# A change to a kernel

A Trainium2 kernel in raw Bass. Each change is traced through the code before it is run; then its result is given, and at the end why.

## The inputs

From the reference program:

~~~python
kernel_name = 'mk_seq_postln_d1_jaxref_r4_29c227'
~~~

The reference program's inputs, by name, type and shape:

~~~text
L0_attn_encodings: float32 [8, 512, 256]
L0_attn_attn_W: float32 [256, 768]
L0_attn_attn_b: float32 [768]
L0_attn_out_W: float32 [256, 256]
L0_attn_out_b: float32 [256]
L0_ffn_integration_weight: float32 [256]
L0_ffn_mu: float32 [256]
L0_ffn_router_w1: float32 [256, 64]
L0_ffn_router_b1: float32 [64]
L0_ffn_router_w2: float32 [64, 8]
L0_ffn_router_b2: float32 [8]
L0_ffn_halt_w1: float32 [256, 64]
L0_ffn_halt_b1: float32 [64]
L0_ffn_halt_w2: float32 [64, 1]
L0_ffn_halt_b2: float32 [1]
L0_ffn_expert_w1: float32 [8, 512, 64]
L0_ffn_expert_b1: float32 [8, 64]
L0_ffn_expert_w2: float32 [8, 64, 768]
L0_ffn_expert_b2: float32 [8, 768]
L0_ffn_shared_w1: float32 [512, 64]
L0_ffn_shared_b1: float32 [64]
L0_ffn_shared_w2: float32 [64, 768]
L0_ffn_shared_b2: float32 [768]
L0_ffn_shared_weight: float32 []
L0_ffn_refine_w1: float32 [256, 512]
L0_ffn_refine_b1: float32 [512]
L0_ffn_refine_w2: float32 [512, 256]
L0_ffn_refine_b2: float32 [256]
~~~

## The kernel

This version passes the check below. Parts that the changes do not touch are left out, as marked.

~~~python
from contextlib import ExitStack
from concourse import mybir
from concourse.bass import IndirectOffsetOnAxis, ds
ALU = mybir.AluOpType
ACT = mybir.ActivationFunctionType
AX = mybir.AxisListType
F32 = mybir.dt.float32
BF16 = mybir.dt.bfloat16
F16 = mybir.dt.float16
U32 = mybir.dt.uint32
P = 128
SEQS = 8
TOK = 512
NT = TOK // P
D = 256
# ... lines 16 to 25 left out
E = 8
HID = 64
CTRL = 3 * D
RH = 2 * D
RC = RH // P
# ... lines 31 to 33 left out
    def __init__(self, per_round, rnd, before=0):
        self.before, self.per_round, self.n = rnd * per_round + before, per_round, 0
# ... lines 36 to 44 left out
def variance(dve, nc, step, steps, res, n, var_ready, eps=EPS):
    v = nc.vector
    for t in range(NT):
        last = v.bn_stats(n["stats"][:, t, :], res[:, t, :])
# ... lines 49 to 52 left out
        last = v.bn_aggr(n["mv"][:, t, :], n["stats"][:, t, :])
# ... lines 54 to 56 left out
def reciprocal_root(dve, nc, step, steps, n, rstd_raw, rnd):
    v, y, tmp = nc.vector, n["rstd"][:], n["tmp"][:]
# ... lines 59 to 76 left out
        last = nc.vector.tensor_scalar(out[:, t, :], res[:, t, :], n["mv"][:, t, 0:1], n["rstd"][:, t:t + 1],
                                       ALU.subtract, ALU.mult)
    return last
def attention(nc, encodings, attn_W, attn_b, out_W, out_b, parts_dram, normed_dram):
    with ExitStack() as ctx:
# ... lines 82 to 84 left out
        def sem(name, start=0):
            s = ctx.enter_context(nc.semaphore(name))
            if start:
                primed.append((s, start))
            return s
# ... lines 90 to 98 left out
        one = sb("one", [1, 2], F32)
# ... lines 100 to 118 left out
        res = sb("res", [P, NT, D], F32)
        norm = norm_buffers(sb, "att")
        normed = sb("normed", [P, NT, D], F32)
        weights_in = sem("weights_in")
        const_step = sem("const_step")
        consts = sem("consts")
        bias_ps = sem("bias_ps")
        bias_ok = sem("bias_ok")
        x_full = [sem(f"x_full{p}") for p in range(2)]
# ... lines 128 to 146 left out
        res_ready = sem("res_ready")
# ... lines 148 to 186 left out
        x_dram = encodings.rearrange("s (t p) d -> s p t d", p=P)
# ... lines 188 to 269 left out
        def _(pool):
# ... lines 271 to 300 left out
            def residual(b, p, nth):
                pool.wait_ge(x_full[p], 16 * (nth + 1))
                if not (isinstance(b, int) and b < 2):
                    pool.wait_ge(res_ready, b - 1)
                g.tensor_tensor(xo[p][:], x_in[p][:], bias_o[:].unsqueeze(1).to_broadcast([P, NT, D]),
                                ALU.add).then_inc(x_added, 1)
# ... lines 307 to 401 left out
        def _(dve):
# ... lines 403 to 473 left out
            def residual(st):
                dve.wait_ge(x_added, st.b)
                for u in range(2):
                    src, free = filled(st, f"o{u}")
                    v.tensor_tensor(res[:, 2 * u:2 * u + 2, :], src.rearrange("p (t d) -> p t d", d=D),
                                    xo[1 - st.p][:, 2 * u:2 * u + 2, :], ALU.add).then_inc(free, 1)
                for u in range(2):
                    bank, use = st.spot(f"o{u}")
                    dve.wait_ge(main_freed[bank], use + 1 + 1)
                v.memset(norm["tmp"][:], 0.0).then_inc(res_ready, 1)
# ... lines 484 to 528 left out
        def _(pe):
            t_ = nc.tensor
            pe.wait_ge(consts, 1)
# ... lines 532 to 550 left out
            def turn_x(st):
                pe.wait_ge(x_full[st.p], 16 * (st.half + 2))
# ... lines 553 to 653 left out
            def step(st, more):
# ... lines 655 to 658 left out
                for pair in range(PAIRS):
                    for u in range(BLOCKS):
                        dst, done = ring(st, f"e{pair}{u}")
                        fill(by_key, p, pair, u, dst,
                             (0, ((1, slice(0, 3 * P)), (3, slice(3 * P, TOK))), 2)).then_inc(done, 1)
# ... lines 664 to 690 left out
def experts(nc, w, normed_dram, out):
    with ExitStack() as ctx:
        def sb(name, shape, dt):
            return ctx.enter_context(nc.sbuf_tensor(name, shape, dt))
        def sem(name):
            return ctx.enter_context(nc.semaphore(name))
        GROUPS = SEQS
        TILES = GROUPS * NT
        QUADS = 18
# ... lines 700 to 706 stand in the diff
        xv_dram = nc.dram_tensor("xv_dram", [TILES * P, 2 * D], F32).ap()
        b2_dram = nc.dram_tensor("b2_dram", [3, E + 1, CTRL], F16).ap()
        b1_dram = nc.dram_tensor("b1_dram", [3, E * HID], F16).ap()
        rf_dram = nc.dram_tensor("rf_dram", [P, 4 * KC * RH], F16).ap()
        ps = ctx.enter_context(nc.psum_tensor("exp_ps", [P, 8, 512], F32))
        RINGS = 4
        def slot_ps(n):
            return ps[:, RINGS + 2 * (n % 2):RINGS + 2 * (n % 2) + 2, :].rearrange("p a n -> p (a n)")
        xs = sb("xs", [P, TILES, XW], F32)
        vs = sb("vs", [P, TILES, D], F32)
# ... lines 717 to 720 left out
        wrh = sb("wrh", [P, KC, P], F32)
        wrh_hl = sb("wrh_hl", [P, 2, KC, P], F16)
        w2rh = sb("w2rh", [P, E + 1], F32)
# ... lines 724 to 726 left out
        before = sb("before", [P, P], F16)
# ... lines 728 to 731 left out
        b2rh = sb("b2rh", [P, E + 1], F32)
# ... lines 733 to 762 left out
        norm = norm_buffers(sb, "exp")
        ct_flat = ct[:].rearrange("p b t n -> p (b t n)")
        rb_flat = rb[:].rearrange("p b t n -> p (b t n)")
        xg_flat = xg[:]
        def view(flat, at, a, n):
            return flat[:, at:at + a * n].rearrange("p (a n) -> p a n", a=a)
        W1_COLS = (E + 1) * HID
        vs_flat = vs[:].rearrange("p t d -> p (t d)")
        w2_32 = view(vs_flat, 2048, E, CTRL)
        w1_32 = view(ct_flat, 0, 2 * KC, W1_COLS)
        w2s_32 = ct_flat[:, 2304:2304 + CTRL]
        rf1_32 = view(rb_flat, 0, KC, RH)
        rf2_32 = view(rb_flat, KC * RH, RC, D)
# ... lines 776 to 798 stand in the diff
        gp = ct_flat.bitcast(F16)[:, 0:2 * RC * TOK].rearrange("p (a c n) -> p a c n", a=2, c=RC)
        gr32 = view(ct_flat, 2048, RC, TOK)
        iw = ct_flat[:, 4096:4096 + D]
        rf_b2 = ct_flat[:, 4096 + D:4096 + 2 * D]
        res = view(rb_flat, 0, NT, D)
        x1b = [view(rb_flat, 1024 * (1 + i), NT, D) for i in range(2)]
        final = view(rb_flat, 3072, NT, D)
        early_in = sem("early_in")
        late_in = sem("late_in")
        const_step = sem("e_const_step")
        consts = sem("e_consts")
# ... lines 810 to 820 left out
        rf_in = sem("rf_in")
# ... lines 822 to 825 left out
        x_full = [sem(f"e_x_full{g}") for g in range(GROUPS)]
        xm_ready = sem("xm_ready")
# ... lines 828 to 830 left out
        ctrl_freed = [sem(f"ctrl_freed{s}") for s in range(2)]
        hi_done = sem("hi_done")
        h_ready = sem("h_ready")
        dve_step = sem("dve_step")
        gates_ready = sem("gates_ready")
        gates_done = sem("gates_done")
        onehot_ready = sem("onehot_ready")
# ... lines 838 to 845 stand in the diff
        pool_step = sem("pool_step")
        mul_done = sem("mul_done")
        ew_done = sem("ew_done")
# ... lines 849 to 865 stand in the diff
            return n < W_B or W_S2 <= n < W_D
        def it_of(n):
            return 1 if n < W_S2 else 2
        def uses(n):
            return 2 * n if n <= W_S2 else 2 * W_S2 + 4 * (n - W_S2)
# ... lines 871 to 882 left out
        for q in range(QUADS):
            FILLS += [f"dx{q}_{c}" for c in range(2 * KC)] + [f"dh{q}"]
        for g in range(GROUPS):
            FILLS += [f"ex{g}_{c}" for c in range(KC)] + [f"eh{g}_{c}" for c in range(RC)]
        NTH = {name: n for n, name in enumerate(FILLS)}
        XTH = {name: n for n, name in enumerate(f for f in FILLS if f[1] == "x")}
        block = ctx.enter_context(nc.Block())
        x_dram = normed_dram.rearrange("s (t p) d -> s p t d", p=P)
# ... lines 891 to 912 stand in the diff
                load(cols_raw[HID:P, 0:1], w["halt_b1"].unsqueeze(1), early_in)
# ... lines 914 to 935 stand in the diff
            sync.wait_ge(consts, 2)
            sync.wait_ge(bias_split, 2)
            sync.dma_start(b2_dram.rearrange("a e n -> e a n"), b2_split).then_inc(rows_out, 16)
            sync.dma_start(b1_dram.unsqueeze(0), b1_split).then_inc(rows_out, 16)
            sync.wait_ge(rows_out, 32)
            for part in range(3):
                load(w2_low[HID + part:HID + part + 1, :].rearrange("p (e n) -> p e n", n=CTRL),
                     b2_dram[part].unsqueeze(0), rows_in)
                for r in range(2):
                    load(b1_parts[part:part + 1, :].rearrange("p (e r h) -> p e r h", r=2, h=HID)[:, :, r, :],
                         b1_dram[part].rearrange("(e h) -> e h", h=HID).unsqueeze(0), rows_in)
            sync.wait_ge(rf_ready, 2)
# ... lines 948 to 969 stand in the diff
                tiles = slice(g * NT, (g + 1) * NT)
                sync.dma_start(xv[g][:, :, 0:D], xs[:, tiles, 0:D]).then_inc(xv_stored[g], 16)
                sync.dma_start(xv[g][:, :, D:], vs[:, tiles, :]).then_inc(xv_stored[g], 16)
            for q in range(QUADS):
                store_results(W_D + q, rs2_dram, q, D)
            sync.wait_ge(rf_stored, 32)
            load(rf_flat, rf_dram, rf_in)
            for i in range(2):
                sync.wait_ge(rs_stored[i], 16 * stores_before(EWS, i))
# ... lines 979 to 989 left out
        def _(pool):
            steps = Steps(0, 0)
            g_ = nc.gpsimd
            def then():
                pool.wait_ge(const_step, steps.next())
            g_.memset(w2rh[:], 0.0).then_inc(consts, 1)
            g_.memset(ident[:], 1.0).then_inc(const_step, 1)
            then()
            g_.affine_select(out=ident[:], in_=ident[:], compare_op=ALU.is_equal, fill=0.0,
                             base=0, pattern=[[-1, P]], channel_multiplier=1).then_inc(const_step, 1)
            then()
            g_.memset(zeros[:], 0.0).then_inc(zeros_ready, 1)
            g_.memset(half[:], 0.5).then_inc(const_step, 1)
            then()
            g_.memset(w2_low[:], 0.0).then_inc(const_step, 1)
            then()
            g_.memset(b1_parts[:], 0.0).then_inc(const_step, 1)
            then()
            g_.memset(h_h1[:], 1.0).then_inc(const_step, 1)
# ... lines 1009 to 1014 stand in the diff
                    channel_multiplier=1).then_inc(consts, 1)
            def center(g):
                pool.wait_ge(x_full[g], 16)
                tile = xs[:, g * NT:(g + 1) * NT, 0:D]
                g_.tensor_tensor(tile, tile, mu[:].unsqueeze(1).to_broadcast([P, NT, D]),
                                 ALU.subtract).then_inc(xm_ready, 1)
# ... lines 1021 to 1027 stand in the diff
            g_.affine_select(out=before[:], in_=before[:], compare_op=ALU.is_ge, fill=0.0,
                             base=-1, pattern=[[1, P]], channel_multiplier=-1).then_inc(const_step, 1)
            then()
            for e in range(E):
                g_.memset(numbers[:, e:e + 1], float(e)).then_inc(const_step, 1)
                then()
            g_.iota(steps128[:], [[P, TILES]], base=0, channel_multiplier=0,
                    allow_small_or_imprecise_dtypes=True).then_inc(const_step, 1)
            then()
            g_.iota(tile_no[:], [[1, SLOTS]], base=0, channel_multiplier=0,
                    allow_small_or_imprecise_dtypes=True).then_inc(const_step, 1)
            then()
            g_.memset(gate_one[:], 1.0).then_inc(consts, 1)
# ... lines 1041 to 1043 left out
            pool.wait_ge(pads_zero, 16 * QUADS)
            for t in range(TILES):
                for k in range(2):
                    g_.indirect_dma_start(xs_dram, IndirectOffsetOnAxis(pos[:, 2 * t + k:2 * t + k + 1], 0),
                                          xs[:, t, :], None).then_inc(scattered[t // NT], 16)
            def products(n, x):
# ... lines 1050 to 1053 left out
                g_.tensor_tensor(m, m, b, ALU.subtract).then_inc(pool_step, 1)
                pool.wait_ge(pool_step, n - W_B + 1)
                g_.tensor_tensor(m, m, x, ALU.mult).then_inc(mul_done, 1)
            for q in range(QUADS):
                products(W_B + q, xg_it1(q)[:, :, 0:D])
            def gather1(t):
                if t >= CBS:
                    pool.wait_ge(comb_done, t - CBS + 1)
                for k in range(2):
                    g_.indirect_dma_start(cb1(t)[:, k, :], None, rs1_dram,
                                          IndirectOffsetOnAxis(pos[:, 2 * t + k:2 * t + k + 1], 0)
                                          ).then_inc(cb_full[t % CBS], 16)
            pool.wait_ge(ew_done, W_S2)
# ... lines 1067 to 1069 left out
                gather1(t)
            for g in range(GROUPS):
                for t in range((g + 2) * NT, min((g + 3) * NT, TILES)):
# ... lines 1073 to 1115 stand in the diff
            s.preload_act_table_set("gelu_and_others")
            act.wait_ge(early_in, 16 * EARLY)
            s.activation(gate_t[:], gate_in[:], ACT.Tanh, scale=0.5).then_inc(gate_ready, 1)
            s.copy(wrh_hl[:, 0], wrh[:]).then_inc(w1_high, 1)
            act.wait_ge(w1_scaled, 1)
            for r in range(2):
                last = s.copy(w1[:, 0, :, :, r, :], w1_32.rearrange("p c (e h) -> p c e h", h=HID))
# ... lines 1123 to 1146 left out
            casts("r", 0, KC, True)
            for g in range(GROUPS):
                gelu_router(f"rr{g}", f"rl{g - 1}" if g else None)
# ... lines 1150 to 1156 stand in the diff
            act.wait_ge(gates_ready, 1)
            s.activation(gates_t[:], gates[:], ACT.Tanh, scale=0.5).then_inc(gates_done, 1)
            def tanhs(n):
                par, it = n % 2, it_of(n)
                if n >= 2:
                    act.wait_ge(ew_done, n - 2 + 1)
# ... lines 1163 to 1166 left out
                for u in range(uses(n), uses(n + 1)):
                    act.wait_ge(ctrl_filled[u % 2], u // 2 + 1)
                    i = u - uses(n)
                    if it == 1:
# ... lines 1171 to 1174 left out
                        s.activation(rb[:, par, 2 * i:2 * i + 2, D:], raw[:, :, 0:D],
                                     ACT.Relu).then_inc(ctrl_freed[u % 2], 1)
                    else:
# ... lines 1178 to 1181 left out
                        s.activation(rb[:, par, i, D:], raw[:, D:2 * D], ACT.Relu).then_inc(ctrl_freed[u % 2], 1)
# ... lines 1183 to 1227 left out
            def rstd(g):
                s.preload_act_table_set("natural_log_exp_and_others")
                rsqrt_guess(act, nc, norm, norm_sems, g)
                s.preload_act_table_set("gelu_and_others")
            act.wait_ge(ew_done, EWS)
            for g in range(GROUPS):
                casts("e", g, KC)
                if g:
                    act.wait_ge(ctrl_filled[(uses(EWS) + g - 1) % 2], (uses(EWS) + g - 1) // 2 + 1)
# ... lines 1237 to 1243 left out
        def _(dve):
            v = nc.vector
            chain = Steps(0, 0)
            def then():
                dve.wait_ge(dve_step, chain.next())
# ... lines 1249 to 1262 left out
            v.tensor_tensor(cols[:], src[:, 0:2 + RC], cols_raw[:], ALU.add).then_inc(free, 1)
            dve.wait_ge(gate_ready, 1)
            v.tensor_scalar(gate[:, 0:1], gate_t[:], 0.5, 0.5, ALU.mult, ALU.add)
            v.tensor_scalar(gate[:, 1:2], gate_t[:], -0.5, 0.5, ALU.mult, ALU.add).then_inc(cols_ready, 1)
# ... lines 1267 to 1273 left out
            def hidden(n, name, hl, h1):
                freed(name)
                v.tensor_copy(h1[0:HID, :], hl[0:HID, :])
                v.tensor_tensor(hl[HID:P, :], g32[HID:P, :], hl[HID:P, :], ALU.subtract).then_inc(h_ready, 1)
            def route(g):
                src, free = filled(f"rl{g}")
                tiles = slice(g * NT, (g + 1) * NT)
                v.tensor_tensor(logits[:, tiles, :], src[:, 0:NT * 16].rearrange("p (t c) -> p t c", t=NT)[:, :, 0:E + 1],
                                b2rh[:].unsqueeze(1).to_broadcast([P, NT, E + 1]), ALU.add).then_inc(free, 1)
# ... lines 1283 to 1285 left out
                last.then_inc(dve_step, 1)
                then()
                for t in range(g * NT, (g + 1) * NT):
# ... lines 1289 to 1302 stand in the diff
                                    w2_top[0:HID, 0:E * CTRL].rearrange("p (e n) -> p e n", n=CTRL), ALU.subtract)
# ... lines 1304 to 1313 stand in the diff
                    then()
                    v.tensor_copy(b2_split[:, 1, :], b2_32).then_inc(dve_step, 1)
                    then()
                    v.tensor_tensor(b2_split[:, 2, :], b2_32, b2_split[:, 1, :], ALU.subtract).then_inc(bias_split, 1)
                    v.tensor_copy(b1_split[:, 0, :], b1_32).then_inc(dve_step, 1)
                    then()
                    v.tensor_tensor(b1_32, b1_32, b1_split[:, 0, :], ALU.subtract).then_inc(dve_step, 1)
                    then()
# ... lines 1322 to 1329 stand in the diff
                    v.tensor_tensor(rf1_out[:, 1], rf1_32, rf1_out[:, 0], ALU.subtract).then_inc(rf_ready, 1)
                    v.tensor_tensor(rf2_out[:, 1], rf2_32, rf2_out[:, 0], ALU.subtract).then_inc(rf_ready, 1)
                hidden(g, f"rs{g}", hl_all[:, 2 * g, :], h1)
# ... lines 1333 to 1337 left out
            v.tensor_copy(top_f[:], top_at[:, :, 0:2]).then_inc(dve_step, 1)
            then()
            dve.wait_ge(consts, 3)
# ... lines 1341 to 1344 left out
            def stream_weights(tiles, it):
                n = tiles.stop - tiles.start
                v.tensor_scalar(halt[:, tiles], gates_t[:, tiles, 1], -0.025, -0.025, ALU.mult, ALU.add).then_inc(dve_step, 1)
                then()
                v.tensor_tensor(nwx[it][:, tiles, :], weights[:, tiles, :],
                                halt[:, tiles].unsqueeze(2).to_broadcast([P, n, STREAMS]), ALU.mult).then_inc(dve_step, 1)
# ... lines 1351 to 1353 left out
            v.tensor_scalar(weights[:, :, 2], gates_t[:, :, 0], -0.5, 0.5, ALU.mult, ALU.add).then_inc(dve_step, 1)
            then()
            v.tensor_scalar(weights[:, :, 1:3], weights[:, :, 1:3], gate[:, 1:2], None, ALU.mult)
            v.tensor_copy(weights[:, :, 0], gate[:, 0:1].to_broadcast([P, TILES])).then_inc(dve_step, 1)
# ... lines 1358 to 1365 left out
            while d < J:
                nxt = run[0] if prev is not run[0] else run[1]
                v.tensor_copy(nxt[:, :, 0:d], prev[:, :, 0:d])
                v.tensor_tensor(nxt[:, :, d:], prev[:, :, d:], prev[:, :, 0:J - d], ALU.add).then_inc(dve_step, 1)
# ... lines 1370 to 1373 left out
            v.tensor_tensor(over, count.unsqueeze(2).to_broadcast([P, E, TILES]),
                            steps128[:].unsqueeze(1).to_broadcast([P, E, TILES]), ALU.is_gt).then_inc(dve_step, 1)
            then()
            v.tensor_reduce(small[:, 0, :], over, AX.X, ALU.add).then_inc(dve_step, 1)
            then()
            src_row, d = 0, 1
            while d < E:
                v.tensor_copy(small[:, src_row + 1, 0:d], small[:, src_row, 0:d])
                v.tensor_tensor(small[:, src_row + 1, d:], small[:, src_row, d:], small[:, src_row, 0:E - d],
                                ALU.add).then_inc(dve_step, 1)
# ... lines 1384 to 1389 left out
            v.tensor_tensor(small[:, 5, :], ends, small[:, 0, :], ALU.subtract).then_inc(dve_step, 1)
# ... lines 1391 to 1393 left out
            v.tensor_scalar(small[:, 6, :], small[:, 5, :], float(P), None, ALU.mult).then_inc(dve_step, 1)
            then()
            v.tensor_scalar(tile_expert[:], slot_of, float(E - 1), None, ALU.min).then_inc(tiles_ready, 1)
            v.tensor_tensor(total, prev, total, ALU.subtract).then_inc(dve_step, 1)
            then()
            v.tensor_tensor(total, total, small[:, 6, :].unsqueeze(2).to_broadcast([P, E, J]), ALU.add).then_inc(dve_step, 1)
            then()
            src, free = filled("rank")
            v.tensor_tensor(run[0], src.rearrange("p (j e) -> p e j", e=E), total, ALU.add).then_inc(free, 1)
            freed("rank")
            mine = vs_flat[:, 512 * 2:512 * 3].rearrange("p (j e) -> p j e", e=E)
            v.tensor_tensor(mine, run[0].rearrange("p e j -> p j e"), onehot[:], ALU.mult).then_inc(dve_step, 1)
            then()
            pos_f = vs_flat[:, 512 * 7:512 * 7 + J]
            v.tensor_reduce(pos_f, mine, AX.X, ALU.add).then_inc(dve_step, 1)
# ... lines 1409 to 1416 left out
            def velocity(n, vel):
                par = n % 2
                a, gg, m = ct[:, par, :, 0:D], ct[:, par, :, 2 * D:], rb[:, par, :, D:]
                dve.wait_ge(mul_done, n - W_B + 1)
                v.scalar_tensor_tensor(a, a, 1.0, vel, ALU.add, ALU.mult).then_inc(dve_step, 1)
                then()
                v.scalar_tensor_tensor(m, a, -10.0, m, ALU.mult, ALU.add).then_inc(dve_step, 1)
                then()
                v.scalar_tensor_tensor(rb[:, par, :, 0:D], gg, 1.0, m, ALU.add, ALU.mult).then_inc(ew_done, 1)
            def first_velocity(n):
                par = n % 2
                m = rb[:, par, :, D:]
                if n < W_B:
                    tiles = slice((n - W_S1) * NT, (n - W_S1 + 1) * NT)
                    dve.wait_ge(ln_done, n + 1)
                    v.tensor_tensor(m, m, ct[:, par, :, 0:D], ALU.subtract).then_inc(dve_step, 1)
                    then()
                    v.tensor_tensor(m, m, xs[:, tiles, 0:D], ALU.mult).then_inc(dve_step, 1)
                    then()
                else:
                    dve.wait_ge(mul_done, n - W_B + 1)
                v.scalar_tensor_tensor(rb[:, par, :, 0:D], ct[:, par, :, D:2 * D], 1.0, m, ALU.add,
                                       ALU.mult).then_inc(ew_done, 1)
            def add_shared1(g):
                n = W_S1 + g
                dve.wait_ge(ew_done, n + 1)
# ... lines 1443 to 1472 left out
            def combine1(g):
                for t in range(g * NT, (g + 1) * NT):
                    dve.wait_ge(cb_full[t % CBS], 32 * (t // CBS + 1))
                    for k in range(2):
# ... lines 1477 to 1479 left out
                        if k == 0:
                            last.then_inc(dve_step, 1)
                            then()
                    last.then_inc(comb_done, 1)
            def halts(g):
                src, free = filled(f"cl{g}")
                tiles = slice(g * NT, (g + 1) * NT)
                v.tensor_tensor(gates[:, tiles, 1], src[:, 0:NT * 16].rearrange("p (t c) -> p t c", t=NT)[:, :, 0],
                                b2rh[:, E:E + 1].to_broadcast([P, NT]), ALU.add).then_inc(free, 1)
# ... lines 1489 to 1493 left out
            def add_shared2(g):
                n = W_S2 + g
                dve.wait_ge(ew_done, n + 1)
# ... lines 1497 to 1523 left out
            hidden(W_D, "dh0", h_hl, h_h1)
            for q in range(QUADS):
                if q + 1 < QUADS:
                    lows("d", q + 1, 2 * KC)
                absolute(W_D + q)
                if q:
                    velocity(W_D + q - 1, xg_it2(q - 1)[:, :, D:])
                if q + 1 < QUADS:
# ... lines 1532 to 1539 stand in the diff
                        if k == 0:
                            last.then_inc(dve_step, 1)
                            then()
                    last.then_inc(comb_done, 1)
            def refine_low(g):
                for c in range(RC):
                    freed(f"eh{g}_{c}")
                    v.tensor_tensor(gp[:, 1, c, :], gr32[:, c, :], gp[:, 0, c, :], ALU.subtract).then_inc(h_ready, 1)
# ... lines 1548 to 1561 stand in the diff
            def finish(g, steps):
                reciprocal_root(dve, nc, norm_step, steps, norm, norm_sems[2], g)
# ... lines 1564 to 1575 stand in the diff
                    steps = spread_of(g - 1)
# ... lines 1577 to 1585 stand in the diff
            t_ = nc.tensor
            def ring(name):
                n = NTH[name]
# ... lines 1589 to 1591 left out
            def slot(u):
                if u >= 2:
                    pe.wait_ge(ctrl_freed[u % 2], u // 2)
# ... lines 1595 to 1631 left out
            pe.wait_ge(consts, 2)
            pe.wait_ge(early_in, 16 * EARLY)
# ... lines 1634 to 1657 left out
            for g in range(GROUPS):
# ... lines 1659 to 1661 left out
                for c in range(KC):
                    last = t_.matmul(dst, wrh[:, c, :], xT32[:, c, :], start=(c == 0), stop=(c == KC - 1))
                last.then_inc(done, 1)
# ... lines 1665 to 1672 stand in the diff
                    last = t_.matmul(dst[:, 16 * t:16 * t + E + 1], rh[:, t * P:(t + 1) * P], w2rh[:],
                                     start=True, stop=True)
                last.then_inc(done, 1)
# ... lines 1676 to 1678 left out
            control(W_S1, hl_all[:, 0, :], hl_all[:, 1, :], SHARED_AT)
# ... lines 1680 to 1691 left out
            def routed_hidden(name, chunks, es):
                dst, done = ring(name)
                flat = w1[:].rearrange("p a c e r h -> p a c (e r h)")
                for i in range(NT):
                    tok = slice(i * P, (i + 1) * P)
                    o = dst[:, tok]
                    for c in range(chunks):
                        hi, lo = flat[:, 0, c, ds(es[i] * P, P)], flat[:, 1, c, ds(es[i] * P, P)]
                        t_.matmul(o, hi, xT[:, 0, c, tok], start=(c == 0), stop=False)
                        t_.matmul(o, hi, xT[:, 1, c, tok], start=False, stop=False)
                        t_.matmul(o, lo, xT[:, 0, c, tok], start=False, stop=False)
# ... lines 1703 to 1709 stand in the diff
                for c in range(count):
                    lows_ready(f"{kind}x{i}_{c}")
            def offsets(es):
# ... lines 1713 to 1717 left out
            for q in range(QUADS):
# ... lines 1719 to 1731 left out
            def token_hidden(g):
# ... lines 1733 to 1742 left out
                for t in range(NT):
                    last = t_.matmul(dst[:, 16 * t:16 * t + 1], rh[:, t * P:(t + 1) * P], w2rh[:, E:E + 1],
# ... lines 1745 to 1748 left out
            for g in range(GROUPS):
                if g + 1 < GROUPS:
                    turn_state(g + 1)
                control(W_S2 + g, h_hl, h_h1, SHARED_AT)
# ... lines 1753 to 1759 stand in the diff
            ready("d", 0, 2 * KC)
            es = quad_experts(0)
            routed_hidden("dh0", 2 * KC, es)
            for q in range(QUADS):
                if q + 1 < QUADS:
                    turn_sorted2(q + 1)
                control(W_D + q, h_hl, h_h1, offsets(es))
                if q + 1 < QUADS:
# ... lines 1768 to 1770 left out
            pe.wait_ge(rf_in, 16 * 3)
            for g in range(GROUPS):
                pe.wait_ge(comb_done, TILES + NT * (g + 1))
# ... lines 1774 to 1786 left out
                for t in range(NT):
                    tok = slice(t * P, (t + 1) * P)
                    o = dst[:, t * D:(t + 1) * D]
                    for c in range(RC):
                        if t == 0:
                            pe.wait_ge(h_ready, EWS + RC * g + c + 1)
# ... lines 1793 to 1796 left out
def build(nc, args, out):
    a = dict(zip([n.replace("L0_", "") for n in _INS], args))
    parts_dram = nc.dram_tensor("parts_dram", [SEQS, 2, 3, 2, P, TOK], BF16).ap()
    normed_dram = nc.dram_tensor("normed_dram", [SEQS, TOK, D], F32).ap()
# ... lines 1801 to 1826 left out
~~~

## The check

Each version is built for the chip and then run in the instruction-level simulator with its race detector on. The run must end, and the outputs must be finite and agree with the reference within bounds. A version can fail by a data race, a semaphore race, a deadlock, NaN or inf, wrong values, a read of memory that it has not written, or a refusal by the build. The simulator fills memory that was never written with NaN and refuses most reads of bytes that still belong to an earlier tile. The race detector takes semaphore waits and drains, with what follows from them, as order. Queue order serves between TensorE's matmuls and transposes, except in the row-tile case below; on another engine it does not order a compute instruction's write after an earlier compute instruction's read, whatever the distance. It also counts as data races, when nothing orders them, two engines on one PSUM bank and 32-partition quadrant, reads included; two matmuls from different row tiles of one tiling mode into one bank and quadrant; and two Pool instructions in which different Q7 cores both read or both write the same 16 partitions, the cores being counted from each operand's start partition. A wait on an engine's compute instruction covers its earlier compute instructions. Most reads of SBUF or PSUM bytes last written under another tensor's name are refused, padding included.

## Change 1, to the kernel above

~~~diff
--- before.py
+++ after.py
@@ -700,7 +700,8 @@
         SLOTS = QUADS * NT
         XW = D + 4
         CBW = 2 * 2 * D
-        CBS, CB2S = 6, 8
+        CBS, CB2S = 6, 24
+        B_RING, D_RING = 5, 7
         xs_dram = nc.dram_tensor("xs_dram", [SLOTS * P, XW], F32).ap()
         rs1_dram = nc.dram_tensor("rs1_dram", [SLOTS * P, 2 * D], F32).ap()
         rs2_dram = nc.dram_tensor("rs2_dram", [SLOTS * P, D], F32).ap()
@@ -776,23 +777,26 @@
         b2_32 = ct_flat[0:E + 1, 3072:3072 + CTRL]
         b2_split = view(ct_flat.bitcast(F16), 2 * 3840, 3, CTRL)[0:E + 1]
         b1_32 = rb_flat[0:1, 2048:2048 + E * HID]
+        iw_32 = rb_flat[:, 2560:2560 + D]
         b1_split = view(vs_flat.bitcast(F16), 2 * 1024, 3, E * HID)[0:1]
         rf_split = rb_flat.bitcast(F16)[:, 2 * 3072:2 * 3072 + 2 * KC * RH]
         rf_split2 = ct_flat.bitcast(F16)[:, 2 * 5000:2 * 5000 + 2 * RC * D]
         xT32 = view(vs_flat, 0, KC, TOK)
-        hl_all = view(xg_flat.bitcast(F16), 2 * 2064, 2 * GROUPS, TOK)
+        hl_all = view(xg_flat.bitcast(F16), 2 * 2096, 2 * GROUPS, TOK)
         def sort_view(i):
             return view(vs_flat, 512 * i, E, 2 * TILES)
         def xg_it1(q):
-            at = (q % 3) * 2064
+            at = (q % B_RING) * NT * XW
             return xg_flat[:, at:at + NT * XW].rearrange("p (t n) -> p t n", t=NT)
         def xg_it2(q):
-            at = (q % 3) * 2064
-            return xg_flat[:, at:at + NT * 2 * D].rearrange("p (t n) -> p t n", t=NT)
+            i = q % D_RING
+            flat, at = (xg_flat, i * NT * 2 * D) if i < 3 else (vs_flat, (i - 3) * NT * 2 * D)
+            return flat[:, at:at + NT * 2 * D].rearrange("p (t n) -> p t n", t=NT)
         def cb1(t):
             return view(xg_flat, (t % CBS) * CBW, 2, 2 * D)
         def cb2(t):
-            return view(xg_flat, 2048 + (t % CB2S) * 2 * D, 2, D)
+            i = t % CB2S
+            return view(xg_flat, 2048 + i * 2 * D, 2, D) if i < 8 else view(vs_flat, (i - 8) * 2 * D, 2, D)
         rf_flat = xg_flat.bitcast(F16)[:, 0:4 * KC * RH]
         rf1 = rf_flat[:, 0:2 * KC * RH].rearrange("p (a c n) -> p a c n", a=2, c=KC)
         rf2 = rf_flat[:, 2 * KC * RH:].rearrange("p (a c n) -> p a c n", a=2, c=RC)
@@ -838,8 +842,8 @@
         pos_ready = sem("pos_ready")
         tiles_ready = sem("tiles_ready")
         scattered = [sem(f"scattered{g}") for g in range(GROUPS)]
-        xg_full = [sem(f"xg_full{i}") for i in range(3)]
-        gx_full = [sem(f"gx_full{i}") for i in range(3)]
+        xg_full = [sem(f"xg_full{i}") for i in range(B_RING)]
+        gx_full = [sem(f"gx_full{i}") for i in range(D_RING)]
         tanh_done = sem("tanh_done")
         abs_done = sem("abs_done")
         ln_done = sem("ln_done")
@@ -849,17 +853,16 @@
         acc_done = sem("acc_done")
         rs_stored = [sem(f"rs_stored{i}") for i in range(2)]
         cb_full = [sem(f"cb_full{i}") for i in range(CBS)]
-        cb2_full = [sem(f"cb2_full{i}") for i in range(CB2S)]
+        cb2_full = [sem(f"cb2_full{g}") for g in range(GROUPS)]
         comb_done = sem("comb_done")
         xv_stored = [sem(f"xv_stored{g}") for g in range(GROUPS)]
         x1_full = [sem(f"x1_full{i}") for i in range(2)]
-        refined_taken = sem("refined_taken")
-        refine_step = sem("refine_step")
+        x1b_ready = sem("x1b_ready")
         norm_step = sem("e_norm_step")
         norm_sems = (sem("e_var_ready"), sem("e_rstd_step"), sem("e_rstd_raw"))
-        res_ready = sem("e_res_ready")
         final_ready = sem("final_ready")
         final_stored = sem("final_stored")
+        bias2_scaled = sem("bias2_scaled")
         W_S1, W_B, W_S2, W_D = 0, GROUPS, GROUPS + QUADS, 2 * GROUPS + QUADS
         EWS = 2 * GROUPS + 2 * QUADS
         def is_shared(n):
@@ -891,22 +894,25 @@
         out_dram = out.rearrange("s (t p) d -> s p t d", p=P)
         def quad_rows(dram, q):
             return dram.rearrange("(q t p) d -> q p t d", p=P, t=NT)[q]
-        EARLY = 1 + 4 + 1 + 2 + 1 + 1 + 1 + 2 + 2 + 1
-        LATE = 1 + 1 + 2 + 2 + 1 + 1 + 2 + 2
+        EARLY = 1 + 2 + 1 + 4 + 1 + 1 + 1 + 2 + 1 + 2 + 2 + 1 + 2
+        LATE = 2 + 2 + 2 + 1 + 1
         @block.sync
         def _(sync):
             def load(dst, src, loaded):
                 sync.dma_start(dst, src).then_inc(loaded, 16)
+            load(xs[:, 0:NT, 0:D], x_dram[0], x_full[0])
             load(mu[:], w["mu"].partition_broadcast(P), early_in)
-            load(xs[:, 0:NT, 0:D], x_dram[0], x_full[0])
+            load(wrh[:, :, 0:HID], w["router_w1"].rearrange("(c p) n -> p c n", p=P), early_in)
+            load(wrh[:, :, HID:P], w["halt_w1"].rearrange("(c p) n -> p c n", p=P), early_in)
+            load(w1_32[:, :, E * HID:], w["shared_w1"].rearrange("(c p) h -> p c h", p=P), early_in)
             for c in range(2 * KC):
                 load(w1_32[:, c, 0:E * HID].rearrange("p (e h) -> p e h", h=HID),
                      w["expert_w1"].rearrange("e (c p) h -> c p e h", p=P)[c], early_in)
-            load(w1_32[:, :, E * HID:], w["shared_w1"].rearrange("(c p) h -> p c h", p=P), early_in)
-            load(wrh[:, :, 0:HID], w["router_w1"].rearrange("(c p) n -> p c n", p=P), early_in)
-            load(wrh[:, :, HID:P], w["halt_w1"].rearrange("(c p) n -> p c n", p=P), early_in)
             load(rf1_32, w["refine_w1"].rearrange("(c p) n -> p c n", p=P), early_in)
             load(gate_in[:], w["shared_weight"].partition_broadcast(P), early_in)
+            load(b1_32, w["expert_b1"].rearrange("e h -> (e h)").unsqueeze(0), early_in)
+            load(b2rh[:, 0:E], w["router_b2"].partition_broadcast(P), early_in)
+            load(b2rh[:, E:E + 1], w["halt_b2"].partition_broadcast(P), early_in)
             with nc.allow_non_contiguous_dma(reason="biases as columns"):
                 load(mu_cols[:], w["mu"].rearrange("(c p) -> p c", p=P), early_in)
                 load(cols_raw[0:HID, 0:1], w["router_b1"].unsqueeze(1), early_in)
@@ -914,22 +920,20 @@
                 for r in range(2):
                     load(cols_raw[r * HID:(r + 1) * HID, 1:2], w["shared_b1"].unsqueeze(1), early_in)
                 load(cols_raw[:, 2:], w["refine_b1"].rearrange("(c p) -> p c", p=P), early_in)
+            sync.wait_ge(consts, 1)
+            load(w2rh[0:HID, 0:E], w["router_w2"], early_in)
+            with nc.allow_non_contiguous_dma(reason="a column"):
+                load(w2rh[HID:P, E:E + 1], w["halt_w2"], early_in)
             for g in range(1, GROUPS):
                 load(xs[:, g * NT:(g + 1) * NT, 0:D], x_dram[g], x_full[g])
-            sync.wait_ge(consts, 1)
-            load(w2rh[0:HID, 0:E], w["router_w2"], late_in)
-            with nc.allow_non_contiguous_dma(reason="a column"):
-                load(w2rh[HID:P, E:E + 1], w["halt_w2"], late_in)
-            load(b2rh[:, 0:E], w["router_b2"].partition_broadcast(P), late_in)
-            load(b2rh[:, E:E + 1], w["halt_b2"].partition_broadcast(P), late_in)
-            load(b2_32[0:E], w["expert_b2"], late_in)
-            load(b2_32[E:E + 1], w["shared_b2"].unsqueeze(0), late_in)
-            load(b1_32, w["expert_b1"].rearrange("e h -> (e h)").unsqueeze(0), late_in)
-            load(rf2_32, w["refine_w2"].rearrange("(c p) n -> p c n", p=P), late_in)
             for r in range(2):
                 load(w2_32[r * HID:(r + 1) * HID], w["expert_w2"].rearrange("e h n -> h e n"), late_in)
             for r in range(2):
                 load(w2s_32[r * HID:(r + 1) * HID, :], w["shared_w2"], late_in)
+            load(b2_32[0:E], w["expert_b2"], late_in)
+            load(b2_32[E:E + 1], w["shared_b2"].unsqueeze(0), late_in)
+            load(rf2_32, w["refine_w2"].rearrange("(c p) n -> p c n", p=P), late_in)
+            load(iw_32, w["integration_weight"].partition_broadcast(P), late_in)
             sync.wait_ge(zeros_ready, 1)
             for q in range(QUADS):
                 sync.dma_start(quad_rows(xs_dram, q), zeros[:].unsqueeze(1).to_broadcast([P, NT, XW])).then_inc(pads_zero, 16)
@@ -948,22 +952,22 @@
             sync.dma_start(rf_dram[:, 0:2 * KC * RH], rf_split).then_inc(rf_stored, 16)
             sync.dma_start(rf_dram[:, 2 * KC * RH:], rf_split2).then_inc(rf_stored, 16)
             def load_sorted(q):
-                if q == 1:
+                if q == 2:
                     sync.wait_ge(ctrl_filled[1], uses(W_B) // 2)
-                if q >= 3:
-                    sync.wait_ge(ew_done, W_B + q - 3 + 1)
-                load(xg_it1(q), quad_rows(xs_dram, q), xg_full[q % 3])
+                if q >= B_RING:
+                    sync.wait_ge(ew_done, W_B + q - B_RING + 1)
+                load(xg_it1(q), quad_rows(xs_dram, q), xg_full[q % B_RING])
             def store_results(n, dram, q, width):
                 sync.wait_ge(ew_done, n + 1)
                 sync.dma_start(quad_rows(dram, q), rb[:, n % 2, :, 0:width]).then_inc(rs_stored[n % 2], 16)
             for g in range(GROUPS):
                 sync.wait_ge(scattered[g], 16 * 2 * NT)
-            for q in range(3):
+            for q in range(B_RING):
                 load_sorted(q)
             for q in range(QUADS):
                 store_results(W_B + q, rs1_dram, q, 2 * D)
-                if q + 3 < QUADS:
-                    load_sorted(q + 3)
+                if q + B_RING < QUADS:
+                    load_sorted(q + B_RING)
             xv = xv_dram.rearrange("(g t p) d -> g p t d", p=P, t=NT)
             for g in range(GROUPS):
                 sync.wait_ge(comb_done, NT * (g + 1))
@@ -1009,6 +1013,8 @@
             then()
             g_.memset(ones[:], 1.0).then_inc(const_step, 1)
             then()
+            g_.memset(hl_all[HID:P].rearrange("p (g a) n -> p g a n", a=2)[:, :, 1, :], 1.0).then_inc(const_step, 1)
+            then()
             g_.memset(xs[:, :, D:], 0.0).then_inc(const_step, 1)
             then()
             g_.iota(xs[:, :, D:D + 1].bitcast(U32), [[P, TILES], [0, 1]], base=0,
@@ -1021,7 +1027,6 @@
             pool.wait_ge(early_in, 16 * EARLY)
             center(0)
             g_.tensor_scalar(w1_32[:, KC:, :], w1_32[:, KC:, :], 20.0, None, ALU.mult).then_inc(w1_scaled, 1)
-            pool.wait_ge(late_in, 16 * LATE)
             center(1)
             g_.memset(before[:], 1.0).then_inc(const_step, 1)
             then()
@@ -1073,43 +1078,48 @@
                     gather1(t)
                 products(W_S2 + g, xs[:, g * NT:(g + 1) * NT, 0:D])
             def gather_state(q):
-                if q >= 3:
-                    pool.wait_ge(ew_done, W_D + q - 3 + 1)
+                if q == 3:
+                    pool.wait_ge(ew_done, W_D)
+                if q >= D_RING:
+                    pool.wait_ge(ew_done, W_D + q - D_RING + 1)
                 for t in range(NT):
                     g_.indirect_dma_start(xg_it2(q)[:, t, :], None, xv_dram,
                                           IndirectOffsetOnAxis(ids[:, q * NT + t:q * NT + t + 1], 0)
-                                          ).then_inc(gx_full[q % 3], 16)
+                                          ).then_inc(gx_full[q % D_RING], 16)
             for g in range(GROUPS):
                 pool.wait_ge(xv_stored[g], 32)
             pool.wait_ge(comb_done, TILES)
-            for q in range(3):
+            AHEAD = D_RING - 2
+            for q in range(AHEAD):
                 gather_state(q)
             for q in range(QUADS):
                 products(W_D + q, xg_it2(q)[:, :, 0:D])
-                if q + 3 < QUADS:
-                    gather_state(q + 3)
+                if q + AHEAD < QUADS:
+                    gather_state(q + AHEAD)
             def gather2(t):
                 if t >= CB2S:
                     pool.wait_ge(comb_done, TILES + t - CB2S + 1)
                 for k in range(2):
                     g_.indirect_dma_start(cb2(t)[:, k, :], None, rs2_dram,
                                           IndirectOffsetOnAxis(pos[:, 2 * t + k:2 * t + k + 1], 0)
-                                          ).then_inc(cb2_full[t % CB2S], 16)
+                                          ).then_inc(cb2_full[t // NT], 16)
+            def residual(g):
+                pool.wait_ge(x1_full[g % 2], 16 * (g // 2 + 1))
+                g_.tensor_tensor(x1b[g % 2], x1b[g % 2], rf_b2.unsqueeze(1).to_broadcast([P, NT, D]),
+                                 ALU.add).then_inc(x1b_ready, 1)
             pool.wait_ge(ew_done, EWS)
             for i in range(2):
                 pool.wait_ge(rs_stored[i], 16 * stores_before(EWS, i))
-            for t in range(CB2S):
+            for t in range(2 * NT):
                 gather2(t)
-            pool.wait_ge(rf_in, 16 * 3)
+            pool.wait_ge(bias2_scaled, 1)
+            residual(0)
             for g in range(GROUPS):
-                for t in range(CB2S + g * NT, min(CB2S + (g + 1) * NT, TILES)):
-                    gather2(t)
-                pool.wait_ge(refined_taken, g + 1)
-                g_.tensor_tensor(res, res, iw.unsqueeze(1).to_broadcast([P, NT, D]),
-                                 ALU.mult).then_inc(refine_step, 1)
-                pool.wait_ge(refine_step, g + 1)
-                pool.wait_ge(x1_full[g % 2], 16 * (g // 2 + 1))
-                g_.tensor_tensor(res, res, x1b[g % 2], ALU.add).then_inc(res_ready, 1)
+                if g + 2 < GROUPS:
+                    for t in range((g + 2) * NT, (g + 3) * NT):
+                        gather2(t)
+                if g + 1 < GROUPS:
+                    residual(g + 1)
         @block.scalar
         def _(act):
             s = nc.scalar
@@ -1150,7 +1160,7 @@
                 gelu_hidden(g, f"rs{g}", hl_all[:, 2 * g, :], True)
                 if g + 1 < GROUPS:
                     casts("r", g + 1, KC, True)
-                if g == 0:
+                if g == 1:
                     act.wait_ge(late_in, 16 * LATE)
                     s.copy(w2_top[:, 0:E * CTRL].rearrange("p (e n) -> p e n", n=CTRL), w2_32)
                     s.copy(w2_top[:, E * CTRL:], w2s_32).then_inc(w2_high, 1)
@@ -1289,14 +1299,14 @@
                     last = v.max_index(top_at[:, t, :], top[:, t, :], logits[:, t, 0:E])
                 last.then_inc(dve_step, 1)
                 then()
-            dve.wait_ge(late_in, 16 * LATE)
+            dve.wait_ge(early_in, 16 * EARLY)
             src, free = filled("brow")
             v.tensor_tensor(b1_32, src[0:1, :], b1_32, ALU.add).then_inc(free, 1)
             freed("brow")
             lows("r", 0, KC)
             for g in range(GROUPS):
                 h1 = hl_all[:, 2 * g + 1, :]
-                if g == 0:
+                if g == 2:
                     dve.wait_ge(late_in, 16 * LATE)
                     dve.wait_ge(w2_high, 1)
                     v.tensor_tensor(w2_low[0:HID, 0:E * CTRL].rearrange("p (e n) -> p e n", n=CTRL), w2_32[0:HID],
@@ -1304,10 +1314,7 @@
                     v.tensor_tensor(w2_low[0:HID, E * CTRL:], w2s_32[0:HID], w2_top[0:HID, E * CTRL:],
                                     ALU.subtract).then_inc(w2_ready, 1)
                     dve.wait_ge(w2_ready, 1)
-                    for gg in range(GROUPS):
-                        last = v.memset(hl_all[HID:P, 2 * gg + 1, :], 1.0)
-                    last.then_inc(dve_step, 1)
-                    then()
+                if g == 3:
                     v.tensor_copy(b2_split[:, 0, :], b2_32).then_inc(dve_step, 1)
                     then()
                     v.tensor_tensor(b2_32, b2_32, b2_split[:, 0, :], ALU.subtract).then_inc(dve_step, 1)
@@ -1322,8 +1329,12 @@
                     v.tensor_copy(b1_split[:, 1, :], b1_32).then_inc(dve_step, 1)
                     then()
                     v.tensor_tensor(b1_split[:, 2, :], b1_32, b1_split[:, 1, :], ALU.subtract).then_inc(bias_split, 1)
+                if g == 4:
                     rf1_out = rf_split.rearrange("p (a c n) -> p a c n", a=2, c=KC)
                     rf2_out = rf_split2.rearrange("p (a c n) -> p a c n", a=2, c=RC)
+                    v.scalar_tensor_tensor(rf2_32, rf2_32, 0.5, iw_32.unsqueeze(1).to_broadcast([P, RC, D]),
+                                           ALU.mult, ALU.mult).then_inc(dve_step, 1)
+                    then()
                     v.tensor_copy(rf1_out[:, 0], rf1_32)
                     v.tensor_copy(rf2_out[:, 0], rf2_32).then_inc(rf_high, 1)
                     dve.wait_ge(rf_high, 1)
@@ -1532,8 +1543,8 @@
                     hidden(W_D + q + 1, f"dh{q + 1}", h_hl, h_h1)
             velocity(W_D + QUADS - 1, xg_it2(QUADS - 1)[:, :, D:])
             def combine2(g):
+                dve.wait_ge(cb2_full[g], 16 * 2 * NT)
                 for t in range(g * NT, (g + 1) * NT):
-                    dve.wait_ge(cb2_full[t % CB2S], 32 * (t // CB2S + 1))
                     for k in range(2):
                         last = v.scalar_tensor_tensor(xs[:, t, 0:D], cb2(t)[:, k, :], nwx[1][:, t, k + 1:k + 2],
                                                       xs[:, t, 0:D], ALU.mult, ALU.add)
@@ -1548,14 +1559,14 @@
             def take(g):
                 u = uses(EWS) + g
                 dve.wait_ge(ctrl_filled[u % 2], u // 2 + 1)
+                dve.wait_ge(x1b_ready, g + 1)
                 if g:
                     dve.wait_ge(final_ready, g)
-                v.tensor_tensor(res, slot_ps(u).rearrange("p (t d) -> p t d", d=D),
-                                rf_b2.unsqueeze(1).to_broadcast([P, NT, D]), ALU.add).then_inc(ctrl_freed[u % 2], 1)
+                v.tensor_tensor(res, slot_ps(u).rearrange("p (t d) -> p t d", d=D), x1b[g % 2],
+                                ALU.add).then_inc(ctrl_freed[u % 2], 1)
+            def spread_of(g):
+                u = uses(EWS) + g
                 dve.wait_ge(ctrl_freed[u % 2], u // 2 + 1)
-                v.memset(norm["tmp"][:], 0.0).then_inc(refined_taken, 1)
-            def spread_of(g):
-                dve.wait_ge(res_ready, g + 1)
                 steps = Steps(NORM_STEPS, g)
                 variance(dve, nc, norm_step, steps, res, norm, norm_sems[0], EPS / 4)
                 return steps
@@ -1564,12 +1575,11 @@
                 if g:
                     dve.wait_ge(final_stored, 16 * g)
                 normalised(nc, final, res, norm).then_inc(final_ready, 1)
+            dve.wait_ge(rf_in, 16 * 3)
+            v.scalar_tensor_tensor(rf_b2, rf_b2, 0.5, iw, ALU.mult, ALU.mult).then_inc(bias2_scaled, 1)
             combine2(0)
             lows("e", 0, KC)
             combine2(1)
-            dve.wait_ge(rf_in, 16 * 3)
-            v.tensor_scalar(iw, iw, 0.5, None, ALU.mult).then_inc(dve_step, 1)
-            then()
             for g in range(GROUPS):
                 if g:
                     lows("e", g, KC)
@@ -1577,9 +1587,9 @@
                 refine_low(g)
                 if g:
                     finish(g - 1, steps)
-                take(g)
                 if g + 2 < GROUPS:
                     combine2(g + 2)
+                take(g)
             finish(GROUPS - 1, spread_of(GROUPS - 1))
         @block.tensor
         def _(pe):
@@ -1665,8 +1675,6 @@
                 shared_hidden(f"rs{g}", KC)
                 if g + 1 < GROUPS:
                     turn_x(g + 1)
-                if g == 0:
-                    pe.wait_ge(late_in, 16 * LATE)
                 lows_ready(f"rr{g}")
                 dst, done = ring(f"rl{g}")
                 for t in range(NT):
@@ -1703,7 +1711,7 @@
                     last = t_.matmul(o, b1_parts[:, ds(es[i] * P, P)], ones[:], start=False, stop=True)
                 last.then_inc(done, 1)
             def turn_sorted1(q):
-                pe.wait_ge(xg_full[q % 3], 16 * (q // 3 + 1))
+                pe.wait_ge(xg_full[q % B_RING], 16 * (q // B_RING + 1))
                 for c in range(KC):
                     turn(f"bx{q}_{c}", lambda t: xg_it1(q)[:, t, c * P:(c + 1) * P])
             def ready(kind, i, count):
@@ -1753,7 +1761,7 @@
                 if g + 1 < GROUPS:
                     token_hidden(g + 1)
             def turn_sorted2(q):
-                pe.wait_ge(gx_full[q % 3], 16 * NT * (q // 3 + 1))
+                pe.wait_ge(gx_full[q % D_RING], 16 * NT * (q // D_RING + 1))
                 for c in range(2 * KC):
                     turn(f"dx{q}_{c}", lambda t: xg_it2(q)[:, t, c * P:(c + 1) * P])
             turn_sorted2(0)
~~~

### Trace

1. The hunks, in order.
 - CB2S goes 8→24, and B_RING=5 and D_RING=7 are added.
 - `iw_32` is new in `rb_flat`. `hl_all` moves to float 2096. `xg_it1` takes 5 slots of NT*XW. `xg_it2` takes 7 slots over xg and vs, and `cb2` 24 slots over xg and vs.
 - `xg_full` and `gx_full` are resized, and `cb2_full` goes by group. `x1b_ready` and `bias2_scaled` are added; `refined_taken`, `refine_step` and `res_ready` go.
 - Loads are regrouped, with new EARLY and LATE.
 - `load_sorted` has a new ring.
 - Pool: memset of the `hl_all` ones; `late_in` wait dropped; `gather_state`, `gather2` and `residual` rewritten.
 - ACT: w2_top copies move to g==1.
 - DVE: early wait instead of late, setup split over g==2, 3, 4, `rf2_32` scaled; `combine2`, `take` and `spread_of` rewritten.
 - PE: `late_in` wait dropped, ring indices changed.

2. Do the EARLY and LATE counts match the loads? Early: mu 1, wrh 2, shared_w1 1, expert_w1 4, rf1 1, gate_in 1, b1 1, b2rh 2, mu_cols 1, router and halt b1 2, shared_b1 2, refine_b1 1, w2rh 2: 21. The constant 1+2+1+4+1+1+1+2+1+2+2+1+2 is 21. Late: 2+2+2+1+1 = 8, equal to LATE. Consumers use the full total.

3. Could the early loads hang? The w2rh loads sit behind `sync.wait_ge(consts, 1)`, met by Pool's first printed instruction, `g_.memset(w2rh[:], 0.0)`, before Pool waits on `early_in`. No cycle. That wait also orders the memset before the DMA.

4. Moved reads. PE's w2rh matmul lost its `late_in` wait, but PE has `pe.wait_ge(early_in, 16 * EARLY)` and w2rh is now early. DVE's b2rh and `b1_32` are early too, covered by `dve.wait_ge(early_in, 16 * EARLY)`. At g==2 DVE waits `late_in`, which serves `b2_32` at g==3 and `rf2_32`, `iw_32` at g==4. Pool's printed code after its dropped wait reads no late operand.

5. Setup regions in floats. rb: rf1 0–1024, rf2 1024–2048, b1 2048–2560, iw_32 2560–2816, rf_split 3072–4096. These are disjoint. The DVE read of `iw_32` precedes the `rf_split` writes on the same engine, whose `rf_ready` is what lets sync store. ACT's first rb write after the router loop has its gate in lines left out.

6. Does the g==2 wait on `w2_high` deadlock? ACT increments it in its g==1 trip; DVE reaches it only after finishing its own trips 0 and 1. Printed ACT work through g==1 names rr1, rl0, rs1 and the casts of r 2, none of which is printed as waiting on DVE trip 2. New `dve_step` work at g==4 has one increment and one `then()`; the removed memset loop took its increment and its `then()` together.

7. The `hl_all` memset on Pool covers partitions 64–127, the odd a. It starts at partition 64, so its Q7 cores differ from those of 128-partition neighbours; the Trainium skill's GPSIMD page says consecutive Pool instructions are not a barrier between cores. `then()` stands before it and directly after it, closing that. PE's later reads: `pe.wait_ge(consts, 2)` follows the xs iota, which comes after that `then()`. DVE's `v.tensor_copy(h1[0:HID, :], ...)` leaves rows 64–127 alone.

8. xg extents. `hl_all` spans 2096 + 16*512/2 = 6192. The old stride of 2064 = NT*(2D+4), three times, is also 6192, though the declaration is left out. `xg_it1` slots: 0–1040, 1040–2080, 2080–3120, 3120–4160, 4160–5200. Slots 0 and 1 end before 2096. Slot 2 overlaps `hl_all`, and `if q == 2` waits `ctrl_filled[1] >= uses(8)//2 = 8`, the last of 16 shared-1 uses; slots 3 and 4 are issued after it.

9. B ring reuse. q=5 is issued after `store_results` of quad 0 and waits `ew_done >= W_B+1`; q=17 waits W_B+13, quad 12, its slot's previous user. PE waits `xg_full[q % B_RING]` at 16*(q//5+1): quad 17 slot 2 at 64, its fourth load. Correct.

10. D ring. Slots 0–2 take xg 0–6144; slots 3–6 take vs 0–8192, exactly TILES*D. Do the gathers into vs overtake its readers? Pool waits every `xv_stored[g]` at 32, so store DMAs have finished, and at q==3 `ew_done >= W_D`, after the last shared-2 `velocity`, which reads its `vel` before the increment. That Pool wait needs shared products issued earlier on Pool, so it does not cycle. `add_shared2`'s body is left out.

11. Reuse with AHEAD=5: q+5=7 is issued after products of quad 2 and waits W_D+1, quad 0 done. Quad 17 waits W_D+11, quad 10 done, also slot 3. DVE's velocity of that quad is reachable, since its products are already issued. PE waits 64*(q//7+1).

12. cb2: i<8 gives xg 2048–6144; i 8–23 gives vs 0–8192. `rf_flat` uses xg 0–2048. `pool.wait_ge(ew_done, EWS)` precedes the gathers, ending slot reads. `cb2_full[t // NT]` collects 4*2*16 = 128, matching `16 * 2 * NT`. t=24 waits comb_done TILES+1 (t=0 consumed); t=31 waits TILES+8 (t=7).

13. Tail progress. Pool gathers 0–7, then waits `bias2_scaled`; DVE gives it after `rf_in` 48. DVE's combine2(0), combine2(1) have data. Trip 0: combine2(2) needs t=8–11, which Pool issues after residual(0); take(0) needs residual(0). Trip g: combine2(g+2) comes after Pool's residual(g). The sync loads into x1b are left out; if gated by finish(g-2), that ran in DVE trip g-1. No cycle shows. The same left-out lines would have to avoid the deleted names, which cannot be read.

14. take and spread. `dve.wait_ge(x1b_ready, g + 1)` orders the Pool write. res is rewritten after `final_ready >= g`. `spread_of` waits `ctrl_freed` at u//2+1, reached only with take(g)'s own increment. A reload of x1b after a `final_ready` would follow take. The dropped memset of `norm["tmp"]` could matter only if tmp is read before being written; `reciprocal_root`'s body is left out.

15. Values: formerly (psum+b2)*0.5*iw + x1. Now rf2 columns carry 0.5*iw, b2 carries 0.5*iw, and x1 is added on Pool. The broadcasts are along D, equal up to rounding. Pool operands are SBUF only; take has one PSUM input.

16. Forecast: counts, extents and waits agree. The riskiest new access is the gather into vs, closed by `pool.wait_ge(ew_done, W_D)` with the `xv_stored` waits. Residual doubt lies in left-out gates on rb, x1b and tmp; no printed fault remains, so a pass is expected.

Verdict before the run: it passes the check (chance of passing: 80 in 100).

### Result

The version passed the check.

## Why change 1 passed

A near version failed with a data race:

~~~text
RaceCondition: Serialization hazard (Pool instruction with Q7 core 4 writing SBUF partitions 64-79 then Pool instruction with Q7 core 0 writing SBUF partitions 64-79): the earlier instruction is Pool instruction #313 and engine Pool is only synchronized with Pool instructions through #309 when the current instruction issues; two Q7 cores both reading, or both writing, the same 16 SBUF partitions at the same time can corrupt data and hang the Pool engine (seen on trn2 hardware). Make the Pool engine wait for the earlier instruction's completion before it issues the current one.
Earlier instruction:
[cut]
~~~

From that version to this one:

~~~diff
--- before.py
+++ after.py
@@ -1014,4 +1014,6 @@
             g_.memset(ones[:], 1.0).then_inc(const_step, 1)
             then()
+            g_.memset(hl_all[HID:P].rearrange("p (g a) n -> p g a n", a=2)[:, :, 1, :], 1.0).then_inc(const_step, 1)
+            then()
             g_.memset(xs[:, :, D:], 0.0).then_inc(const_step, 1)
             then()
@@ -1027,6 +1029,4 @@
             g_.tensor_scalar(w1_32[:, KC:, :], w1_32[:, KC:, :], 20.0, None, ALU.mult).then_inc(w1_scaled, 1)
             center(1)
-            g_.memset(hl_all[HID:P], 1.0).then_inc(const_step, 1)
-            then()
             g_.memset(before[:], 1.0).then_inc(const_step, 1)
             then()
~~~

The riskiest spot is the new Pool memset of `hl_all[HID:P]`, whose operand starts at partition 64. By the check's rule, Pool compute cores are counted from the operand's start. Core 0 of this memset therefore writes partitions 64–79, which core 4 writes in a Pool instruction starting at partition 0.

The passing version puts the memset between two waits. `g_.memset(ones[:], 1.0).then_inc(const_step, 1)` and `then()` stand before it. Its own `then_inc(const_step, 1)` and `then()` stand between it and `g_.memset(xs[:, :, D:], 0.0)`.

The near version put it straight after `center(1)`, whose `tensor_tensor` covers all 128 partitions and increments only `xm_ready`, on which Pool has no printed wait before the memset. The message matches: core 4, then core 0, on partitions 64–79, with Pool synchronized only through #309. The printed order after the xs memset's `then()` is the iota, `center(0)`, the `w1_32` scaling and `center(1)`, four instructions. So #313 is likely `center(1)`, the later instruction being the `hl_all` memset; the message as printed names neither. The `then()` after that memset protected only what came next.

In the kernel before the change these ones were written by DVE, so this Pool hazard did not arise there.

On a chip. No chip run of this version is shown, and a pass in the simulator leaves that open.

The trace in hindsight. The forecast was right. Step 7 decided it: it saw the start at partition 64, the different Q7 cores, and the `then()` on each side. The recounts hold: EARLY 21, LATE 8, `hl_all` 2096–6192, gather total 128, quad 17 waiting on quads 12 and 10 in the two rings. The final step ranked the gather into `vs` as the riskiest access, while the near run failed at the memset that step 7 had closed. Steps 5, 10, 13 and 14 left gates on `rb`, `add_shared2`, the x1b loads and `norm["tmp"]` open because their lines are left out. The pass settles these for the simulator only.

To carry over. When a Pool write that starts at a nonzero partition is added or moved, count its Q7 cores from that start and check for a Pool wait on both sides, against neighbours that cover the same partitions from partition 0.
